# A change to a kernel

A Trainium2 kernel in raw Bass. Each change is traced through the code before it is run; then its result is given, and at the end why.

## The inputs

The reference program's inputs, by name, type and shape:

~~~text
x: float32 [64, 128, 512]
ctx_2048: float32 [64, 128, 512]
L0_attn_Wq: float32 [512, 512]
L0_attn_bq: float32 [512]
L0_attn_Wk: float32 [512, 512]
L0_attn_bk: float32 [512]
L0_attn_Wv: float32 [512, 512]
L0_attn_bv: float32 [512]
L0_attn_Wo: float32 [512, 512]
L0_attn_bo: float32 [512]
L0_xattn_Wi: float32 [1536, 16]
L0_xattn_bi: float32 [16]
L0_xattn_Wf: float32 [1536, 16]
L0_xattn_bf: float32 [16]
L0_xattn_ln_scale: float32 [512]
L0_ffn_select_weight: float32 [8, 512, 8]
L0_ffn_select_mean_diff: float32 [8, 512]
L0_ffn_imp_center: float32 [8]
L0_ffn_imp_slope: float32 [8]
L0_ffn_lora_update: float32 [8, 512, 8]
L0_ffn_lora_degen: float32 [8, 512, 8]
L0_ffn_bias_w: float32 [8, 512]
L0_ffn_debias_w: float32 [8, 512]
~~~

## The kernel

This version passes the check below. Parts that the changes do not touch are left out, as marked.

~~~python
from collections import namedtuple
from contextlib import ExitStack
import concourse.bass as bass
from concourse import mybir
ALU = mybir.AluOpType
ACT = mybir.ActivationFunctionType
AX_X = mybir.AxisListType.X
F32 = mybir.dt.float32
F32R = mybir.dt.float32r
BF16 = mybir.dt.bfloat16
P = 128
NT = 64
E = 512
CH = E // P
H = 16
D = E // H
HD = D + 1
G = 16
GW = 32 + H
NX = 8
NR = 8
NW = 2 * NX * NR + NX
NL = NX * NR + NX
LN_EPS = 1e-5
ML_EPS = 1e-6
LAGS = 6
PADS = 7
PEEL = 10
class Tile:
    def __init__(self, k, regs=None, dma=None, u=None):
        self.k, self.regs, self.dma, self.u = k, regs, dma, u
    def older(self, n):
        return Tile(self.k - n, self.regs, self.dma, self.u)
    def parity(self):
        return self.k % 2
    def real(self):
        return self.regs is not None or 0 <= self.k < NT
    def index(self):
        return self.k if self.u is None else self.u * 2 + self.k
def upto(tile, back=0):
    if tile.regs is None:
        return min(max(tile.k + 1 - back, 0), NT)
    return tile.regs[tile.k + 1 - back]
def upto_quarter(tile, j):
    if tile.regs is None:
        return 4 * tile.k + j + 1
    return tile.regs[("quarter", 4 * tile.k + j + 1)]
def landed(tile, pieces):
    if tile.dma is None:
        return 16 * pieces * (tile.k // 2 + 1)
    return tile.dma[(pieces, tile.k // 2 + 1)]
def stored(tile):
    return 16 * tile.k if tile.dma is None else tile.dma[("out", tile.k)]
def bass_decoder(nc, x, ctx, wq, wk, wv, wo, bqkv, bo, rope, ident, mask_l, mask_r, head_rows,
                 w_gate, b_gate, ln_scale, w_expert, debias, degen, expert_rows, out):
    with ExitStack() as stack:
        def sb(name, shape, dt=F32):
            return stack.enter_context(nc.sbuf_tensor(name, shape, dt))
        def sem(name):
            return stack.enter_context(nc.semaphore(name))
# ... lines 61 to 79 left out
        degen_sb = sb("degen_sb", [NL, E])
# ... lines 81 to 87 left out
        QT = sb("QT", [P, E])
        KT = sb("KT", [P, E])
        VT = sb("VT", [P, E])
        VG = sb("VG", [P, CH, P])
        neg_max = sb("neg_max", [P, 4, 4])
        ex = sb("ex", [P, 4, 4, 32])
        PT = sb("PT", [P, 4, 4, 32])
# ... lines 95 to 116 left out
        FM = sb("FM", [H, P])
# ... lines 118 to 121 left out
        m_dram = nc.dram_tensor("m_rows", (2, H, P), F32, kind="Internal").ap()
# ... lines 123 to 135 left out
        rs2 = sb("rs2", [P, 1])
        x2 = [sb(f"x2_{i}", [P, E]) for i in range(2)]
        rs2sq = sb("rs2sq", [P, 1])
        x2sq = [sb(f"x2sq{i}", [P, 1]) for i in range(2)]
# ... lines 140 to 146 left out
        f_s = sb("f_s", [P, NX])
        f_u = sb("f_u", [P, NX])
        f_v = sb("f_v", [P, NX])
        f_e = sb("f_e", [P, NX])
        f_e1 = sb("f_e1", [P, NX])
        gate = sb("gate", [P, NX])
        g_max = sb("g_max", [P, 1])
        g_key = sb("g_key", [P, NX])
        g_kmax = sb("g_kmax", [P, 1])
        g_rest = [sb(f"g_rest{i}", [P, 1]) for i in range(2)]
        L = sb("L", [P, NL])
        LT = sb("LT", [NL, P])
        y3 = [sb(f"y3_{i}", [P, E]) for i in range(2)]
        st3 = sb("st3", [P, 6])
        mv3 = sb("mv3", [P, 2])
        ve3 = sb("ve3", [P, 1])
        rs3 = sb("rs3", [P, 1])
        yo = sb("yo", [P, E])
        quad = stack.enter_context(nc.psum_tensor("quad", [P, 4, 512], F32))
        bank = {i: stack.enter_context(nc.psum_tensor(f"bank{i}", [P, 512], F32)) for i in range(4, 8)}
        once = """const_in w_in bias_step prod_set shift_ps scale_set
            shift_set pads_set high_set low_set center_set""".split()
        each = """xT_ps xhigh_sb xlow_sb q_ps k_ps v_ps QT_sb KT_sb VT_sb VG_ps VG_sb xres_sb
            S_ps max_sb sub_sb ex_sb sum_sb rec_sb exn_sb PT_sb
            O_ps Ohigh_sb Olow_sb proj_ps r1_sb st1_sb mv1_sb ve1_sb rs1_sb x1_sb
            x1T_ps x1T_sb cT_ps cT_sb c1_ps c1_sb gate_ps gs_sb gabs_sb gexp_sb gln_sb logf_sb
            Fs_sb a_sb M_sb FM_sb aT_ps acol_sb QK_ps H_ps Hs_sb sq_sb
            hn0_sb hn1_sb hn2_sb hnn_sb hvar_sb hve_sb hrs_sb y1_sb y2_sb r2_sb
            st2_sb mv2_sb ve2_sb rs2_sb x2_sb rs2sq_sb
            x2T_ps x2T_sb F_ps fz_sb fz2_sb fn1_sb fn2_sb fn3_sb fs_sb fu_sb fv_sb fe_sb fe1_sb
            gate_sb gmax_sb gkey_sb gkmax_sb oh_sb L_sb LT_ps LT_sb Y_ps y3_sb st3_sb mv3_sb
            ve3_sb rs3_sb yo_sb""".split()
        four = "Dx_sb Dm_sb C_sb".split()
        two = "x_in c_in r_in mb_in".split()
        semaphores = {n: sem(n) for n in once + each + ["y_out", "m_out"]}
        semaphores |= {n: [sem(f"{n}{j}") for j in range(4)] for n in four}
        semaphores |= {n: [sem(f"{n}{j}") for j in range(2)] for n in two}
        s = namedtuple("Semaphores", semaphores)(**semaphores)
        w_in = [[Dx[0][:, i].rearrange("p c n -> p (c n)") for i in range(CH)],
                [Dx[1][:, i].rearrange("p c n -> p (c n)") for i in range(CH)],
                [Mb[0][:, 4 * c:4 * c + 4, :].rearrange("p g n -> p (g n)") for c in range(CH)],
                [Mb[1][:, 4 * c:4 * c + 4, :].rearrange("p g n -> p (g n)") for c in range(CH)]]
        bias_in = [t[0:1, :] for t in (y3[0], y3[1], yo)]
        bias_rest = [t[0:1, :] for t in (x1[0], x1[1], x2[0])]
        consts = [
            *[(bias_in[n], bqkv[:, n * E:(n + 1) * E]) for n in range(3)], (bo_sb[:], bo.broadcast_to([P, E])), (id_sb[:], ident),
            (wg_sb[:], w_gate.rearrange("(m c p) n -> p m c n", p=P, c=CH)), (bg_sb[:], b_gate),
            (lns_sb[:], ln_scale.broadcast_to([P, E])), (wx_sb[:], w_expert.rearrange("(c p) n -> p c n", p=P)),
            (debias_sb[:], debias.rearrange("(c p) n -> p c n", p=P)), (degen_sb[:], degen),
            (xrow_sb[:], expert_rows.unsqueeze(0).broadcast_to([P, 3, NX])),
        ]
        CONST_IN = 16 * len(consts)
        def flat(t):
            return t[:].rearrange("p w v n -> p (w v n)")
        def chunks(t):
            return t[:].rearrange("p c n -> p (c n)")
        def edge(eng, t, *pairs):
            if t.regs is None:
                for semaphore, back in pairs:
                    eng.wait_ge(semaphore, upto(t, back))
        def steps(eng, step, stop=NT):
            for k in range(PEEL):
                step(Tile(k))
            with eng.Fori(PEEL // 2, stop // 2) as u:
                regs = {k: eng.snap(u * 2 + k) for k in range(-LAGS - 2, 3)}
                dma = {(n, k): eng.snap(u * (16 * n) + 16 * n * k) for n in (1, 4) for k in range(-1, 2)}
                dma |= {("out", k): eng.snap(u * 32 + 16 * k) for k in range(-LAGS, 2)}
                for k in range(2):
                    step(Tile(k, regs, dma, u))
            for k in range(stop, NT + LAGS):
                step(Tile(k))
# ... lines 218 to 220 left out
        def _(sp):
            for dst, src in consts:
                sp.dma_start(dst, src).then_inc(s.const_in, 16)
            def load_x(t):
                for w in range(4):
                    rows = xb[t.parity()][32 * w:32 * w + 32, :]
                    sp.dma_start(rows, x_v[t.index(), w]).then_inc(
                        s.x_in[t.parity()], 16)
            def load_res(t):
                sp.dma_start(xr[t.parity()][:], x[t.index()]).then_inc(s.r_in[t.parity()], 16)
            def load_ctx(t):
                sp.dma_start(cb[t.parity()][:], ctx[t.index()]).then_inc(s.c_in[t.parity()], 16)
            def store(t):
                sp.wait_ge(s.yo_sb, upto(t))
                sp.dma_start(out[t.index()], yo[:]).then_inc(s.y_out, 16)
            def spread_M(t):
                sp.wait_ge(s.M_sb, upto(t))
                edge(sp, t, (s.Dx_sb[3], 2))
                sp.dma_start(m_dram[t.parity()], M_row[:]).then_inc(s.m_out, 16)
                sp.wait_ge(s.m_out, stored(t.older(-1)))
                sp.dma_start(Mb[t.parity()][:], m_dram[t.parity()].unsqueeze(0).broadcast_to([P, H, P])).then_inc(
                    s.mb_in[t.parity()], 16)
# ... lines 243 to 249 left out
            def step(a):
# ... lines 251 to 254 left out
                if n1.real():
                    sp.wait_ge(s.cT_ps, upto(n1, 2))
                    load_ctx(n1)
                    sp.wait_ge(s.r1_sb, upto(n1, 2))
                    load_res(n1)
                if f.real():
# ... lines 261 to 266 left out
        def _(pe):
            mm = nc.tensor.matmul
            def transposes(dst, src):
                for c in range(CH):
                    last = nc.tensor.transpose(dst[:, c * P:(c + 1) * P], src[:, c * P:(c + 1) * P], id_sb[:])
                return last
            def bias(b, n):
                mm(bank[b][:], ones_bf[:], bias3[:, n * E:(n + 1) * E], start=True, stop=False)
            def product(b, high, low, n, first):
                for c in range(CH):
                    mm(bank[b][:], high[:, c, :], w_high[n][:, c, :], start=first and c == 0, stop=False)
                    mm(bank[b][:], high[:, c, :], w_low[n][:, c, :], start=False, stop=False)
                for c in range(CH):
                    last = mm(bank[b][:], low[:, c, :], w_high[n][:, c, :], start=False, stop=c == CH - 1)
                return last
            def p_xT(t):
                pe.wait_ge(s.x_in[t.parity()], landed(t, 4))
                edge(pe, t, (s.cT_sb, 1), (s.r1_sb, 2), (s.x1T_sb, 2))
                transposes(bank[5], xb[t.parity()]).then_inc(s.xT_ps, 1)
            def p_q(t):
                if t.k == 0 and t.regs is None:
                    pe.wait_ge(s.low_set, 4)
                pe.wait_ge(s.xlow_sb, upto(t))
                edge(pe, t, (s.xhigh_sb, 0), (s.VT_sb, 1), (s.VG_sb, 1), (s.fn1_sb, 5))
                bias(4, 0)
                product(4, x_high, x_low, 0, False).then_inc(s.q_ps, 1)
            def p_k(t):
                pe.wait_ge(s.x2T_sb, upto(t, 4))
                edge(pe, t, (s.xhigh_sb, 0), (s.xlow_sb, 0), (s.Hs_sb, 3), (s.acol_sb, 2), (s.y3_sb, 6), (s.LT_sb, 6))
                bias(6, 1)
                product(6, x_high, x_low, 1, False).then_inc(s.k_ps, 1)
            def p_v(t):
                edge(pe, t, (s.xhigh_sb, 0), (s.xlow_sb, 0), (s.VG_sb, 1), (s.QT_sb, 0), (s.fn1_sb, 4))
                bias(4, 2)
                product(4, x_high, x_low, 2, False).then_inc(s.v_ps, 1)
            def p_VG(t):
                pe.wait_ge(s.VT_sb, upto(t))
                edge(pe, t, (s.QT_sb, 0), (s.fn1_sb, 4))
                transposes(bank[4], VT).then_inc(s.VG_ps, 1)
            def a_S(t):
                for j in range(4):
                    pe.wait_ge(s.C_sb[j], upto(t, 2))
                edge(pe, t, (s.QT_sb, 0), (s.KT_sb, 0), (s.Ohigh_sb, 1), (s.Olow_sb, 1))
                for w in range(4):
                    mm(quad[:, w, 0:P], pair_l[:], pair_r[:], start=True, stop=True, skip_group_check=True)
                for v in range(4):
                    for c in range(4):
                        cols = slice(v * P + 32 * c, v * P + 32 * c + 32)
                        for w in range(4):
                            rows = slice(32 * w, 32 * w + 32)
                            last = mm(quad[32 * c:32 * c + 32, w, 32 * v:32 * v + 32], QT[rows, cols], KT[rows, cols],
                                      start=False, stop=True, skip_group_check=True, tile_position=(32 * w, 32 * c))
                last.then_inc(s.S_ps, 1)
            def a_O(t):
                pe.wait_ge(s.pads_set, PADS)
                pe.wait_ge(s.PT_sb, upto(t))
                pe.wait_ge(s.VG_sb, upto(t))
                edge(pe, t, (s.sub_sb, 0), *[(s.C_sb[j], 2) for j in range(4)])
                for v in range(4):
                    for w in range(4):
                        for c in range(4):
                            rows = slice(32 * c, 32 * c + 32)
                            last = mm(quad[32 * w:32 * w + 32, c, 32 * v:32 * v + 32], VG[rows, v, 32 * w:32 * w + 32],
                                      PT[rows, w, v, :], start=True, stop=True, skip_group_check=True,
                                      tile_position=(32 * c, 32 * w))
                last.then_inc(s.O_ps, 1)
            def a_proj(t):
                pe.wait_ge(s.Olow_sb, upto(t))
                edge(pe, t, (s.Ohigh_sb, 0), (s.cT_sb, 0), (s.xlow_sb, -1), (s.x1T_sb, 1))
                high = O_high[:].rearrange("p (c n) -> p c n", n=P)
                low = O_low[:].rearrange("p (c n) -> p c n", n=P)
                product(5, high, low, 3, True).then_inc(s.proj_ps, 1)
            def m_cT(t):
                pe.wait_ge(s.c_in[t.parity()], landed(t, 1))
                edge(pe, t, (s.xlow_sb, 0), (s.r1_sb, 1), (s.x1T_sb, 1))
                transposes(bank[5], cb[t.parity()]).then_inc(s.cT_ps, 1)
            def m_c1(t):
                edge(pe, t, (s.cT_sb, 0), (s.gs_sb, 0), (s.Hs_sb, 1))
                for c in range(CH):
                    last = mm(bank[7][:, c * P:(c + 1) * P], cT[t.parity()][:, c, :], center[:], start=True, stop=True)
                last.then_inc(s.c1_ps, 1)
            def m_x1T(t):
                pe.wait_ge(s.x1_sb, upto(t))
                edge(pe, t, (s.cT_sb, 0), (s.xlow_sb, -1), (s.r1_sb, 0))
                transposes(bank[5], x1[t.parity()]).then_inc(s.x1T_ps, 1)
            def m_gate(t):
                pe.wait_ge(s.x1T_sb, upto(t))
                edge(pe, t, (s.cT_sb, 0), (s.c1_sb, 1), (s.Hs_sb, 2))
                for n in range(CH):
                    mm(bank[7][0:GW, 0:P], wg_sb[:, 0, n, :], x1T[t.parity()][:, n, :], start=(n == 0), stop=False)
                for n in range(CH):
                    last = mm(bank[7][0:GW, 0:P], wg_ctx[:, n, :], cT[t.parity()][:, n, :], start=False,
                              stop=(n == CH - 1))
                last.then_inc(s.gate_ps, 1)
            def m_aT(t):
                pe.wait_ge(s.pads_set, PADS)
                pe.wait_ge(s.FM_sb, upto(t))
                pe.wait_ge(s.Hs_sb, upto(t, 1))
                edge(pe, t, (s.y3_sb, 5), (s.x2T_sb, 3), (s.KT_sb, -1), (s.LT_sb, 4))
                nc.tensor.transpose(bank[6][:, 0:H], a_row[:], id_sb[0:H, 0:H])
                nc.tensor.transpose(bank[6][:, H:2 * H], FM[:], id_sb[0:H, 0:H]).then_inc(s.aT_ps, 1)
            def m_QK(t):
                for j in range(3):
                    pe.wait_ge(s.Dm_sb[j], upto(t))
                edge(pe, t, (s.x1T_sb, 0), (s.cT_sb, 0), (s.sub_sb, -1), (s.Ohigh_sb, -1), (s.Olow_sb, -1))
                for n in range(CH):
                    for j in range(4):
                        rows = slice(32 * j, 32 * j + 32)
                        last = mm(quad[:, j, n * P:(n + 1) * P], cT[t.parity()][rows, n, :], x1T[t.parity()][rows, n, :],
                                  start=True, stop=True)
                last.then_inc(s.QK_ps, 1)
            def m_H(t):
                pe.wait_ge(s.LT_sb, upto(t, 3))
                for j in range(4):
                    pe.wait_ge(s.C_sb[j], upto(t))
                edge(pe, t, (s.c1_sb, 0), (s.acol_sb, 0), (s.y3_sb, 4), (s.x2T_sb, 2), (s.KT_sb, -2), (s.gs_sb, -1))
                for h in range(H):
                    last = mm(bank[6 + h // 8][:, (h % 8) * HD:(h % 8 + 1) * HD], Dx[t.parity()][:, h % 4, h // 4, :],
                              c1[:, h, :], start=True, stop=True)
                last.then_inc(s.H_ps, 1)
            def x_x2T(t):
                pe.wait_ge(s.x2_sb, upto(t))
                edge(pe, t, (s.Hs_sb, -1), (s.acol_sb, -2), (s.y3_sb, 2), (s.KT_sb, -3), (s.LT_sb, 2))
                transposes(bank[6], x2[t.parity()]).then_inc(s.x2T_ps, 1)
            def x_F(t):
                pe.wait_ge(s.x2T_sb, upto(t))
                pe.wait_ge(s.QT_sb, upto(t, -4))
                edge(pe, t, (s.VT_sb, -3), (s.VG_sb, -3))
                for c in range(CH):
                    last = mm(bank[4][:, 0:NW], x2T[:, c, :], wx_sb[:, c, :], start=(c == 0), stop=(c == CH - 1))
                last.then_inc(s.F_ps, 1)
            def x_LT(t):
                pe.wait_ge(s.L_sb, upto(t))
                pe.wait_ge(s.KT_sb, upto(t, -5))
                edge(pe, t, (s.Hs_sb, -2), (s.acol_sb, -3), (s.y3_sb, 1), (s.x2T_sb, -1))
                nc.tensor.transpose(bank[6][0:NL, 0:P], L[:], id_sb[:]).then_inc(s.LT_ps, 1)
            def x_Y(t):
                pe.wait_ge(s.acol_sb, upto(t, -4))
                edge(pe, t, (s.LT_sb, 0), (s.Hs_sb, -3), (s.x2T_sb, -1), (s.KT_sb, -5))
                mm(bank[6][:], LT[:], degen_sb[:], start=True, stop=True).then_inc(s.Y_ps, 1)
            pe.wait_ge(s.const_in, CONST_IN)
            pe.wait_ge(s.prod_set, 3)
            pe.wait_ge(s.pads_set, PADS)
            for c in range(CH):
                last = mm(bank[4][:, 0:NW], ones_f[:], wx_prod[:, c, :], start=(c == 0), stop=(c == CH - 1))
            last.then_inc(s.shift_ps, 1)
            pe.wait_ge(s.shift_set, 1)
            pe.wait_ge(s.bias_step, 15)
            pe.wait_ge(s.center_set, 11)
            def step(a):
                b, c, d, e, f, g = [a.older(n) for n in range(1, 7)]
                if c.real():
                    m_gate(c)
                if b.real():
                    a_S(b)
                if d.real():
                    m_H(d)
                if b.real():
                    p_v(b)
                    m_cT(b)
                if c.real():
                    m_aT(c)
                    m_c1(c)
                if b.real():
                    p_VG(b)
                if g.real():
                    x_Y(g)
                if a.real():
                    p_xT(a)
                if b.real():
                    a_O(b)
                if e.real():
                    x_x2T(e)
                if a.real():
                    p_q(a)
                if b.real():
                    a_proj(b)
                if a.real():
                    p_k(a)
                if c.real():
                    m_QK(c)
# ... lines 448 to 455 left out
        def _(act):
            go = nc.scalar.activation
            def p_xT(t):
                act.wait_ge(s.xT_ps, upto(t))
                edge(act, t, (s.q_ps, 1), (s.k_ps, 1), (s.v_ps, 1))
                go(chunks(x_high), bank[5][:], ACT.Copy).then_inc(s.xhigh_sb, 1)
            def p_VG(t):
                act.wait_ge(s.VG_ps, upto(t))
                edge(act, t, (s.O_ps, 1))
                go(chunks(VG), bank[4][:], ACT.Copy).then_inc(s.VG_sb, 1)
            def a_exp(t):
                act.wait_ge(s.sub_sb, upto(t))
                edge(act, t, (s.sum_sb, 1), (s.PT_sb, 1))
                go(flat(ex), flat(ex), ACT.Exp).then_inc(s.ex_sb, 1)
            def a_O(t):
                act.wait_ge(s.O_ps, upto(t))
                edge(act, t, (s.proj_ps, 1))
                go(O_high[:].rearrange("p (g c n) -> p c g n", c=4, n=2),
                   quad[:, :, 0:P].rearrange("p c (g n) -> p c g n", n=2), ACT.Copy).then_inc(s.Ohigh_sb, 1)
            def m_cT(t):
                act.wait_ge(s.cT_ps, upto(t))
                edge(act, t, (s.c1_ps, 2), (s.gate_ps, 2), (s.QK_ps, 2))
                go(chunks(cT[t.parity()]), bank[5][:], ACT.Copy).then_inc(s.cT_sb, 1)
            def m_c1(t):
                act.wait_ge(s.c1_ps, upto(t))
                edge(act, t, (s.H_ps, 1))
                go(c1[:, :, 0:D], bank[7][:].rearrange("p (h d) -> p h d", d=D), ACT.Copy).then_inc(s.c1_sb, 1)
            def m_x1T(t):
                act.wait_ge(s.x1T_ps, upto(t))
                edge(act, t, (s.gate_ps, 2), (s.QK_ps, 2))
                go(chunks(x1T[t.parity()]), bank[5][:], ACT.Copy).then_inc(s.x1T_sb, 1)
            def m_gs(t):
                act.wait_ge(s.gate_ps, upto(t))
                edge(act, t, (s.gabs_sb, 1), (s.logf_sb, 1), (s.a_sb, 1))
                go(gs[:], bank[7][0:GW, 0:P], ACT.Identity, bias=bg_sb[:]).then_inc(s.gs_sb, 1)
            def m_softplus(t):
                act.wait_ge(s.gabs_sb, upto(t))
                go(g_exp[32:GW, :], g_abs[32:GW, :], ACT.Exp).then_inc(s.gexp_sb, 1)
                act.wait_ge(s.gexp_sb, upto(t))
                edge(act, t, (s.logf_sb, 1))
                go(g_ln[32:GW, :], g_exp[32:GW, :], ACT.Ln, bias=1.0).then_inc(s.gln_sb, 1)
            def m_acol(t):
                act.wait_ge(s.aT_ps, upto(t))
                edge(act, t, (s.hn0_sb, 2))
                go(a_col[t.parity()][:], bank[6][:, 0:H], ACT.Copy)
                go(eFM[t.parity()][:], bank[6][:, H:2 * H], ACT.Exp, scale=-1.0).then_inc(s.acol_sb, 1)
            def m_Dx(t, j):
                if j == 2:
                    act.wait_ge(s.mb_in[t.parity()], landed(t, 1))
                    act.wait_ge(s.acol_sb, upto(t))
                    act.wait_ge(s.H_ps, upto(t, 2))
                for n in range(CH):
                    h = 4 * n + j
                    last = go(Dx[t.parity()][:, j, n, :], Mb[t.parity()][:, h, :], ACT.Exp,
                              bias=a_col[t.parity()][:, h:h + 1], scale=-1.0)
                last.then_inc(s.Dx_sb[j], 1)
            def m_Hs(t):
                act.wait_ge(s.H_ps, upto(t))
                edge(act, t, (s.hn1_sb, 1), (s.y1_sb, 1))
                for m in range(2):
                    last = go(Hs[:, 8 * m:8 * m + 8, :], bank[6 + m][:, 0:8 * HD].rearrange("p (h d) -> p h d", d=HD),
                              ACT.Copy)
                last.then_inc(s.Hs_sb, 1)
            def r_sq(t):
                act.wait_ge(s.Hs_sb, upto(t))
                edge(act, t, (s.hvar_sb, 1))
                go(sq[:], Hs[:, :, 0:D], ACT.Square).then_inc(s.sq_sb, 1)
            def x_x2T(t):
                act.wait_ge(s.x2T_ps, upto(t))
                edge(act, t, (s.F_ps, 1))
                go(chunks(x2T), bank[6][:], ACT.Copy).then_inc(s.x2T_sb, 1)
            def x_exp(t):
                act.wait_ge(s.fv_sb, upto(t))
                edge(act, t, (s.fe1_sb, 1))
                go(f_e[:], f_v[:], ACT.Exp, scale=-1.0).then_inc(s.fe_sb, 1)
            def x_LT(t):
                act.wait_ge(s.LT_ps, upto(t))
                edge(act, t, (s.Y_ps, 1))
                go(LT[:], bank[6][0:NL, 0:P], ACT.Copy).then_inc(s.LT_sb, 1)
            nc.scalar.preload_act_table_set("natural_log_exp_and_others")
            act.wait_ge(s.const_in, CONST_IN)
            act.wait_ge(s.w_in, 16 * 4 * CH)
            act.wait_ge(s.scale_set, 1)
            for n in range(4):
                for c in range(CH):
                    last = go(w_high[n][:, c, :], w_in[n][c], ACT.Copy)
                last.then_inc(s.high_set, 1)
            act.wait_ge(s.low_set, 4)
            act.wait_ge(s.pads_set, PADS)
            def step(a):
                b, c, d, e, f = [a.older(n) for n in range(1, 6)]
                if d.real():
                    r_sq(d)
                if f.real():
                    x_exp(f)
                if b.real():
                    m_cT(b)
                if c.real():
                    m_acol(c)
                if b.real():
                    p_VG(b)
                if a.real():
                    p_xT(a)
                if b.real():
                    a_O(b)
                if c.real():
                    m_c1(c)
                    m_Dx(c, 2)
                    m_Dx(c, 0)
                    m_Dx(c, 1)
                if e.real():
                    x_x2T(e)
                if c.real():
                    m_Dx(c, 3)
                if b.real():
                    m_x1T(b)
                    m_gs(b)
                    m_softplus(b)
                if f.real():
                    x_LT(f)
                if a.real():
                    a_exp(a)
                if c.real():
                    m_Hs(c)
            steps(act, step)
        @block.gpsimd
        def _(pool):
            tt = nc.gpsimd.tensor_tensor
            def p_xres(t):
                pool.wait_ge(s.r_in[t.parity()], landed(t, 1))
                pool.wait_ge(s.r1_sb, upto(t, 2))
                tt(xr[t.parity()][:], xr[t.parity()][:], bo_sb[:], ALU.add).then_inc(s.xres_sb, 1)
            def a_scale(t):
                pool.wait_ge(s.rec_sb, upto(t))
                tt(ex[:], ex[:], w_rec[:].unsqueeze(3).broadcast_to([P, 4, 4, 32]), ALU.mult).then_inc(s.exn_sb, 1)
            def m_mask(t, j):
                pool.wait_ge(s.pads_set, PADS)
                pool.wait_ge(s.Dx_sb[j], upto(t))
                nc.gpsimd.affine_select(Dx[t.parity()][:, j], Dx[t.parity()][:, j], compare_op=ALU.is_ge, fill=0.0, base=0,
                                        pattern=[[0, CH], [1, P]],
                                        channel_multiplier=-1).then_inc(s.Dm_sb[j], 1)
            def r_pow(t):
                pool.wait_ge(s.hve_sb, upto(t))
                edge(pool, t, (s.y1_sb, 1))
                tt(h_rs[:], h_ve[:], half_neg[:], ALU.pow).then_inc(s.hrs_sb, 1)
            def r_y2(t):
                pool.wait_ge(s.y1_sb, upto(t))
                tt(r2[:], r2[:], lns_sb[:], ALU.mult).then_inc(s.y2_sb, 1)
            def r_r2(t):
                pool.wait_ge(s.y2_sb, upto(t))
                edge(pool, t, (s.x1_sb, 0))
                tt(r2[:], r2[:], x1[t.parity()][:], ALU.add).then_inc(s.r2_sb, 1)
            def rsqrt(t, ve, rs, ve_sem, rs_sem, used):
                pool.wait_ge(ve_sem, upto(t))
                edge(pool, t, (used, 1))
                tt(rs[:], ve[:], half_neg[:, 0:1], ALU.pow).then_inc(rs_sem, 1)
            pool.wait_ge(s.const_in, CONST_IN)
            nc.gpsimd.memset(half_neg[:], -0.5).then_inc(s.pads_set, 1)
            nc.gpsimd.memset(c1[:], 1.0).then_inc(s.pads_set, 1)
            tt(wg_ctx[:], wg_sb[:, 1], wg_sb[:, 2], ALU.add).then_inc(s.pads_set, 1)
            pool.wait_ge(s.pads_set, PADS)
            pool.wait_ge(s.high_set, 4)
# ... lines 618 to 647 left out
        def _(dve):
# ... lines 649 to 652 left out
            def turn(dst, b):
                return nc.vector.transpose(dst[:].rearrange("p (g h n) -> p h g n", h=H, n=2), bank[b][:])
            def p_QT(t):
                dve.wait_ge(s.q_ps, upto(t))
                edge(dve, t, (s.S_ps, 1))
                turn(QT, 4).then_inc(s.QT_sb, 1)
            def p_KT(t):
                dve.wait_ge(s.k_ps, upto(t))
                edge(dve, t, (s.S_ps, 1))
                turn(KT, 6).then_inc(s.KT_sb, 1)
            def p_VT(t):
                dve.wait_ge(s.v_ps, upto(t))
                edge(dve, t, (s.VG_ps, 1))
                turn(VT, 4).then_inc(s.VT_sb, 1)
            def p_low(t):
                dve.wait_ge(s.xhigh_sb, upto(t))
                edge(dve, t, (s.q_ps, 1), (s.k_ps, 1), (s.v_ps, 1))
                tt(chunks(x_low), bank[5][:], chunks(x_high), ALU.subtract).then_inc(s.xlow_sb, 1)
            scores = quad[:, :, 0:P].rearrange("p w (v n) -> p w v n", n=32)
            def a_max(t):
                dve.wait_ge(s.S_ps, upto(t))
                red(neg_max[:], scores, AX_X, ALU.max, negate=True).then_inc(s.max_sb, 1)
            def a_sub(t):
                dve.wait_ge(s.max_sb, upto(t))
                edge(dve, t, (s.PT_sb, 1))
                tt(ex[:], scores, neg_max[:].unsqueeze(3).broadcast_to([P, 4, 4, 32]), ALU.add).then_inc(s.sub_sb, 1)
            def a_sum(t):
                dve.wait_ge(s.ex_sb, upto(t))
                red(w_sum[:], ex[:], AX_X, ALU.add).then_inc(s.sum_sb, 1)
            def a_rec(t):
                dve.wait_ge(s.sum_sb, upto(t))
                edge(dve, t, (s.exn_sb, 1))
                nc.vector.reciprocal(w_rec[:], w_sum[:]).then_inc(s.rec_sb, 1)
            def a_PT(t):
                dve.wait_ge(s.exn_sb, upto(t))
                edge(dve, t, (s.O_ps, 1))
                nc.vector.transpose(flat(PT), flat(ex)).then_inc(s.PT_sb, 1)
            def a_low(t):
                dve.wait_ge(s.Ohigh_sb, upto(t))
                edge(dve, t, (s.proj_ps, 1))
                tt(O_low[:].rearrange("p (g c n) -> p c g n", c=4, n=2),
                   quad[:, :, 0:P].rearrange("p c (g n) -> p c g n", n=2),
                   O_high[:].rearrange("p (g c n) -> p c g n", c=4, n=2), ALU.subtract).then_inc(s.Olow_sb, 1)
            def norm_stats(t, r, st, mv, ve, st_sem, mv_sem, ve_sem):
                edge(dve, t, (ve_sem, 1))
                nc.vector.bn_stats(st[:], r[:]).then_inc(st_sem, 1)
                dve.wait_ge(s.pads_set, PADS)
                dve.wait_ge(st_sem, upto(t))
                nc.vector.bn_aggr(mv[:], st[:]).then_inc(mv_sem, 1)
                dve.wait_ge(mv_sem, upto(t))
                ts(ve[:], mv[:, 1:2], LN_EPS, None, ALU.add).then_inc(ve_sem, 1)
            def a_r1(t):
                dve.wait_ge(s.proj_ps, upto(t))
                dve.wait_ge(s.xres_sb, upto(t))
                tt(r1[:], bank[5][:], xr[t.parity()][:], ALU.add).then_inc(s.r1_sb, 1)
            def a_stats(t):
                dve.wait_ge(s.r1_sb, upto(t))
                edge(dve, t, (s.rs1_sb, 1))
                norm_stats(t, r1, st1, mv1, ve1, s.st1_sb, s.mv1_sb, s.ve1_sb)
            def a_x1(t):
                dve.wait_ge(s.rs1_sb, upto(t))
                edge(dve, t, (s.r2_sb, 2), (s.x1T_ps, 2))
                ts(x1[t.parity()][:], r1[:], mv1[:, 0:1], rs1[:], ALU.subtract, ALU.mult).then_inc(s.x1_sb, 1)
            def m_abs(t):
                dve.wait_ge(s.gs_sb, upto(t))
                edge(dve, t, (s.gexp_sb, 1))
                stt(out=g_abs[32:GW, :], in0=gs[32:GW, :], scalar=-1.0, in1=gs[32:GW, :], op0=ALU.mult,
                    op1=ALU.min).then_inc(s.gabs_sb, 1)
            def m_scan(t):
# ... lines 722 to 725 left out
                nc.vector.tensor_tensor_scan(Fs[:], log_f[:], zeros[:], 0.0, ALU.add,
                                             ALU.add).then_inc(s.Fs_sb, 1)
                dve.wait_ge(s.Fs_sb, upto(t))
                edge(dve, t, (s.aT_ps, 1))
# ... lines 730 to 735 left out
                dve.wait_ge(s.M_sb, upto(t))
                tt(FM[:], Fs[:], M_row[:], ALU.add).then_inc(s.FM_sb, 1)
            def m_C(t, j):
                dve.wait_ge(s.QK_ps, upto(t))
                dve.wait_ge(s.Dm_sb[j], upto(t))
                stt(out=Dx[t.parity()][:, j], in0=quad[:, j, :].rearrange("p (c n) -> p c n", n=P),
                    scalar=float(D) ** -0.5, in1=Dx[t.parity()][:, j], op0=ALU.mult, op1=ALU.mult).then_inc(s.C_sb[j], 1)
            def r_norm(t):
                dve.wait_ge(s.Hs_sb, upto(t))
                dve.wait_ge(s.acol_sb, upto(t))
                stt(out=h_n0[:], in0=Hs[:, :, D], scalar=-1.0, in1=eFM[t.parity()][:], op0=ALU.mult,
                    op1=ALU.max).then_inc(s.hn0_sb, 1)
                dve.wait_ge(s.hn0_sb, upto(t))
                tt(h_n1[:], Hs[:, :, D], h_n0[:], ALU.max).then_inc(s.hn1_sb, 1)
                dve.wait_ge(s.hn1_sb, upto(t))
                ts(h_n2[:], h_n1[:], ML_EPS, 1e18, ALU.add, ALU.min).then_inc(s.hn2_sb, 1)
                dve.wait_ge(s.hn2_sb, upto(t))
                stt(out=h_nn[:], in0=h_n2[:], scalar=ML_EPS, in1=h_n2[:], op0=ALU.mult, op1=ALU.mult).then_inc(s.hnn_sb, 1)
            def r_var(t):
                dve.wait_ge(s.sq_sb, upto(t))
                red(h_var[:], sq[:], AX_X, ALU.add).then_inc(s.hvar_sb, 1)
                dve.wait_ge(s.hvar_sb, upto(t))
                dve.wait_ge(s.hnn_sb, upto(t))
                edge(dve, t, (s.hrs_sb, 1))
                stt(out=h_ve[:], in0=h_var[:], scalar=1.0 / D, in1=h_nn[:], op0=ALU.mult, op1=ALU.add).then_inc(s.hve_sb, 1)
            def r_y(t):
                dve.wait_ge(s.hrs_sb, upto(t))
                dve.wait_ge(s.x2_sb, upto(t, 1))
                tt(r2[:].rearrange("p (h d) -> p h d", d=D), Hs[:, :, 0:D],
                   h_rs[:].unsqueeze(2).broadcast_to([P, H, D]), ALU.mult).then_inc(s.y1_sb, 1)
            def r_stats(t):
                dve.wait_ge(s.r2_sb, upto(t))
                edge(dve, t, (s.rs2_sb, 1))
                norm_stats(t, r2, st2, mv2, ve2, s.st2_sb, s.mv2_sb, s.ve2_sb)
            def r_x2(t):
                dve.wait_ge(s.rs2_sb, upto(t))
                tt(rs2sq[:], rs2[:], rs2[:], ALU.mult).then_inc(s.rs2sq_sb, 1)
                dve.wait_ge(s.y3_sb, upto(t, 2))
                edge(dve, t, (s.x2T_ps, 2))
                ts(x2[t.parity()][:], r2[:], mv2[:, 0:1], rs2[:], ALU.subtract, ALU.mult)
                dve.wait_ge(s.rs2sq_sb, upto(t))
                ts(x2sq[t.parity()][:], mv2[:, 1:2], rs2sq[:], float(E), ALU.mult, ALU.mult).then_inc(s.x2_sb, 1)
            nw = NX * NR
            def x_shift(t):
                dve.wait_ge(s.F_ps, upto(t))
                edge(dve, t, (s.L_sb, 1), (s.fn2_sb, 1))
                tt(fz[:], bank[4][:, 0:2 * nw], wx_shift[:, 0:2 * nw], ALU.subtract).then_inc(s.fz_sb, 1)
                stt(out=f_n1[:], in0=bank[4][:, 2 * nw:NW], scalar=-2.0, in1=wx_shift[:, 2 * nw:NW],
                    op0=ALU.mult, op1=ALU.add).then_inc(s.fn1_sb, 1)
            def x_choose(t):
                dve.wait_ge(s.fz_sb, upto(t))
                tt(fz2[:], fz[:, 0:nw].rearrange("p (n r) -> p n r", r=NR),
                   fz[:, 0:nw].rearrange("p (n r) -> p n r", r=NR), ALU.mult).then_inc(s.fz2_sb, 1)
                dve.wait_ge(s.fn1_sb, upto(t))
                dve.wait_ge(s.x2_sb, upto(t))
                ts(f_n2[:], f_n1[:], x2sq[t.parity()][:], None, ALU.add).then_inc(s.fn2_sb, 1)
                dve.wait_ge(s.fz2_sb, upto(t))
                red(f_sc[:], fz2[:], AX_X, ALU.add)
                dve.wait_ge(s.fn2_sb, upto(t))
                nc.vector.reciprocal(f_n3[:], f_n2[:]).then_inc(s.fn3_sb, 1)
                dve.wait_ge(s.fn3_sb, upto(t))
                tt(f_s[:], f_sc[:], f_n3[:], ALU.mult).then_inc(s.fs_sb, 1)
                dve.wait_ge(s.fs_sb, upto(t))
                tt(f_u[:], f_s[:], xrow_sb[:, 0, :], ALU.subtract).then_inc(s.fu_sb, 1)
                dve.wait_ge(s.fu_sb, upto(t))
                edge(dve, t, (s.fe_sb, 1))
                tt(f_v[:], f_u[:], xrow_sb[:, 1, :], ALU.mult).then_inc(s.fv_sb, 1)
            def x_gate(t):
                dve.wait_ge(s.fe_sb, upto(t))
                ts(f_e1[:], f_e[:], 1.0, None, ALU.add).then_inc(s.fe1_sb, 1)
                dve.wait_ge(s.fe1_sb, upto(t))
                nc.vector.reciprocal(gate[:], f_e1[:]).then_inc(s.gate_sb, 1)
                dve.wait_ge(s.gate_sb, upto(t))
                red(g_max[:], gate[:], AX_X, ALU.max).then_inc(s.gmax_sb, 1)
                dve.wait_ge(s.gmax_sb, upto(t))
                stt(out=g_key[:], in0=gate[:], scalar=g_max[:], in1=xrow_sb[:, 2, :], op0=ALU.is_equal,
                    op1=ALU.mult).then_inc(s.gkey_sb, 1)
                edge(dve, t, (s.y3_sb, 2))
                ts(g_rest[t.parity()][:], g_max[:], -1.0, 2.0, ALU.mult, ALU.add)
                dve.wait_ge(s.gkey_sb, upto(t))
                red(g_kmax[:], g_key[:], AX_X, ALU.max).then_inc(s.gkmax_sb, 1)
                dve.wait_ge(s.gkmax_sb, upto(t))
                edge(dve, t, (s.LT_ps, 1))
                ts(L[:, nw:NL], g_key[:], g_kmax[:], g_max[:], ALU.is_equal, ALU.mult).then_inc(s.oh_sb, 1)
                dve.wait_ge(s.oh_sb, upto(t))
                tt(L[:, 0:nw].rearrange("p (n r) -> p n r", r=NR),
                   fz[:, nw:2 * nw].rearrange("p (n r) -> p n r", r=NR),
                   L[:, nw:NL].unsqueeze(2).broadcast_to([P, NX, NR]), ALU.mult).then_inc(s.L_sb, 1)
            def x_y3(t):
                dve.wait_ge(s.Y_ps, upto(t))
                dve.wait_ge(s.x2_sb, upto(t))
                edge(dve, t, (s.yo_sb, 2))
                stt(out=y3[t.parity()][:], in0=x2[t.parity()][:], scalar=g_rest[t.parity()][:], in1=bank[6][:],
                    op0=ALU.mult, op1=ALU.add).then_inc(s.y3_sb, 1)
            def x_stats(t):
                dve.wait_ge(s.y3_sb, upto(t))
                edge(dve, t, (s.rs3_sb, 1))
                norm_stats(t, y3[t.parity()], st3, mv3, ve3, s.st3_sb, s.mv3_sb, s.ve3_sb)
            def x_yo(t):
                dve.wait_ge(s.rs3_sb, upto(t))
                dve.wait_ge(s.y_out, stored(t))
                ts(yo[:], y3[t.parity()][:], mv3[:, 0:1], rs3[:], ALU.subtract, ALU.mult).then_inc(s.yo_sb, 1)
            nc.vector.memset(bias3[:], 0.0)
            nc.vector.memset(zeros[:], 0.0).then_inc(s.pads_set, 1)
            nc.vector.memset(ones_f[:], 1.0).then_inc(s.pads_set, 1)
            nc.vector.memset(ones_bf[:], 1.0).then_inc(s.pads_set, 1)
# ... lines 842 to 853 left out
            dve.wait_ge(s.center_set, 11)
            tt(center[:], center[:], id_sb[:], ALU.add).then_inc(s.pads_set, 1)
            dve.wait_ge(s.w_in, 16 * 4 * CH)
            for c in range(CH):
                ts(w_in[0][c], w_in[0][c], float(D) ** -0.5, None, ALU.mult)
            ts(bias_in[0], bias_in[0], float(D) ** -0.5, None, ALU.mult).then_inc(s.scale_set, 1)
            dve.wait_ge(s.scale_set, 1)
            for n in range(3):
# ... lines 862 to 870 left out
            for c in range(CH):
                middle = wx_sb[:, c, 2 * nw:NW]
                tt(wx_prod[:, c, 0:nw].rearrange("p (n r) -> p n r", r=NR),
                   wx_sb[:, c, 0:nw].rearrange("p (n r) -> p n r", r=NR),
                   middle.unsqueeze(2).broadcast_to([P, NX, NR]), ALU.mult)
                last = tt(wx_prod[:, c, nw:2 * nw].rearrange("p (n r) -> p n r", r=NR),
                          wx_sb[:, c, nw:2 * nw].rearrange("p (n r) -> p n r", r=NR),
                          debias_sb[:, c, :].unsqueeze(2).broadcast_to([P, NX, NR]), ALU.mult)
            last.then_inc(s.prod_set, 1)
            tt(wx_prod[:, :, 2 * nw:NW], wx_sb[:, :, 2 * nw:NW], wx_sb[:, :, 2 * nw:NW],
               ALU.mult).then_inc(s.prod_set, 2)
            dve.wait_ge(s.shift_ps, 1)
            nc.vector.tensor_copy(wx_shift[:], bank[4][:, 0:NW]).then_inc(s.shift_set, 1)
# ... lines 884 to 889 left out
            def step(a):
# ... lines 891 to 894 left out
                if f.real():
                    x_choose(f)
                if b.real():
                    a_sum(b)
                    a_rec(b)
                if d.real():
                    r_norm(d)
                if b.real():
                    p_VT(b)
                    a_PT(b)
                if d.real():
                    r_var(d)
                if g.real():
                    x_y3(g)
                if a.real():
                    p_low(a)
                if e.real():
                    r_x2(e)
                if g.real():
                    x_stats(g)
                if b.real():
                    a_low(b)
                if d.real():
                    r_y(d)
                if f.real():
                    x_gate(f)
                if a.real():
                    p_QT(a)
                if b.real():
                    a_r1(b)
# ... lines 925 to 942 left out
def kernel(**inputs):
# ... lines 944 to 953 left out
    cos2, sin2 = np.concatenate([cos, cos], 1), np.concatenate([-sin, sin], 1)
    scale = D ** -0.5
    rope = np.stack([cos2 * scale, sin2 * scale, cos2, sin2], 1).astype(np.float32)
    row_i, col_i = np.arange(P) % 8, np.arange(4 * P) % 8
    mask_l, mask_r = np.zeros((P, P)), np.zeros((P, 4 * P))
# ... lines 959 to 965 left out
    def flat(a):
        return a.transpose(1, 0, 2).reshape(E, NX * NR)
    def gate_rows(a_i, a_f):
        rows = np.zeros((GW, a_i.shape[1]), a_i.dtype)
        rows[0:H], rows[32:GW] = a_i, a_f
        return rows
# ... lines 972 to 992 left out
    for name, a in arrays.items():
        a = np.ascontiguousarray(a)
        ins[f"in_{name}"] = a
        args[name] = nc.dram_tensor(f"in_{name}", a.shape, mybir.dt.from_np(a.dtype), kind="ExternalInput").ap()
    out = nc.dram_tensor("out_dram", (NT, P, E), F32, kind="ExternalOutput").ap()
# ... lines 998 to 1000 left out
~~~

## The check

Each version is built for the chip and then run in the instruction-level simulator with its race detector on. The run must end, and the outputs must be finite and agree with the reference within bounds. A version can fail by a data race, a semaphore race, a deadlock, NaN or inf, wrong values, a read of memory that it has not written, or a refusal by the build. The simulator fills memory that was never written with NaN and refuses most reads of bytes that still belong to an earlier tile. The race detector takes semaphore waits and drains, with what follows from them, as order. Queue order serves between TensorE's matmuls and transposes, except in the row-tile case below; on another engine it does not order a compute instruction's write after an earlier compute instruction's read, whatever the distance. It also counts as data races, when nothing orders them, two engines on one PSUM bank and 32-partition quadrant, reads included; two matmuls from different row tiles of one tiling mode into one bank and quadrant; and two Pool instructions in which different Q7 cores both read or both write the same 16 partitions, the cores being counted from each operand's start partition. A wait on an engine's compute instruction covers its earlier compute instructions. Most reads of SBUF or PSUM bytes last written under another tensor's name are refused, padding included.

## Change 1, to the kernel above

~~~diff
--- before.py
+++ after.py
@@ -156,6 +156,7 @@
         g_rest = [sb(f"g_rest{i}", [P, 1]) for i in range(2)]
         L = sb("L", [P, NL])
         LT = sb("LT", [NL, P])
+        x2r = sb("x2r", [P, E])
         y3 = [sb(f"y3_{i}", [P, E]) for i in range(2)]
         st3 = sb("st3", [P, 6])
         mv3 = sb("mv3", [P, 2])
@@ -175,7 +176,7 @@
             st2_sb mv2_sb ve2_sb rs2_sb x2_sb rs2sq_sb
             x2T_ps x2T_sb F_ps fz_sb fz2_sb fn1_sb fn2_sb fn3_sb fs_sb fu_sb fv_sb fe_sb fe1_sb
             gate_sb gmax_sb gkey_sb gkmax_sb oh_sb L_sb LT_ps LT_sb Y_ps y3_sb st3_sb mv3_sb
-            ve3_sb rs3_sb yo_sb""".split()
+            ve3_sb rs3_sb yo_sb x2r_sb grest_sb""".split()
         four = "Dx_sb Dm_sb C_sb".split()
         two = "x_in c_in r_in mb_in".split()
         semaphores = {n: sem(n) for n in once + each + ["y_out", "m_out"]}
@@ -281,7 +282,8 @@
                 return last
             def p_xT(t):
                 pe.wait_ge(s.x_in[t.parity()], landed(t, 4))
-                edge(pe, t, (s.cT_sb, 1), (s.r1_sb, 2), (s.x1T_sb, 2))
+                pe.wait_ge(s.cT_sb, upto(t, 1))
+                edge(pe, t, (s.r1_sb, 2), (s.x1T_sb, 2))
                 transposes(bank[5], xb[t.parity()]).then_inc(s.xT_ps, 1)
             def p_q(t):
                 if t.k == 0 and t.regs is None:
@@ -341,7 +343,7 @@
                 edge(pe, t, (s.xlow_sb, 0), (s.r1_sb, 1), (s.x1T_sb, 1))
                 transposes(bank[5], cb[t.parity()]).then_inc(s.cT_ps, 1)
             def m_c1(t):
-                edge(pe, t, (s.cT_sb, 0), (s.gs_sb, 0), (s.Hs_sb, 1))
+                edge(pe, t, (s.cT_sb, 0), (s.gs_sb, 0), (s.Hs_sb, 1), (s.y3_sb, 5))
                 for c in range(CH):
                     last = mm(bank[7][:, c * P:(c + 1) * P], cT[t.parity()][:, c, :], center[:], start=True, stop=True)
                 last.then_inc(s.c1_ps, 1)
@@ -350,6 +352,7 @@
                 edge(pe, t, (s.cT_sb, 0), (s.xlow_sb, -1), (s.r1_sb, 0))
                 transposes(bank[5], x1[t.parity()]).then_inc(s.x1T_ps, 1)
             def m_gate(t):
+                pe.wait_ge(s.y3_sb, upto(t, 5))
                 pe.wait_ge(s.x1T_sb, upto(t))
                 edge(pe, t, (s.cT_sb, 0), (s.c1_sb, 1), (s.Hs_sb, 2))
                 for n in range(CH):
@@ -386,7 +389,8 @@
                 last.then_inc(s.H_ps, 1)
             def x_x2T(t):
                 pe.wait_ge(s.x2_sb, upto(t))
-                edge(pe, t, (s.Hs_sb, -1), (s.acol_sb, -2), (s.y3_sb, 2), (s.KT_sb, -3), (s.LT_sb, 2))
+                pe.wait_ge(s.acol_sb, upto(t, -2))
+                edge(pe, t, (s.Hs_sb, -1), (s.KT_sb, -3), (s.LT_sb, 2))
                 transposes(bank[6], x2[t.parity()]).then_inc(s.x2T_ps, 1)
             def x_F(t):
                 pe.wait_ge(s.x2T_sb, upto(t))
@@ -401,9 +405,9 @@
                 edge(pe, t, (s.Hs_sb, -2), (s.acol_sb, -3), (s.y3_sb, 1), (s.x2T_sb, -1))
                 nc.tensor.transpose(bank[6][0:NL, 0:P], L[:], id_sb[:]).then_inc(s.LT_ps, 1)
             def x_Y(t):
-                pe.wait_ge(s.acol_sb, upto(t, -4))
-                edge(pe, t, (s.LT_sb, 0), (s.Hs_sb, -3), (s.x2T_sb, -1), (s.KT_sb, -5))
-                mm(bank[6][:], LT[:], degen_sb[:], start=True, stop=True).then_inc(s.Y_ps, 1)
+                pe.wait_ge(s.c1_sb, upto(t, -4))
+                edge(pe, t, (s.LT_sb, 0), (s.Hs_sb, -3), (s.gs_sb, -4))
+                mm(bank[7][:], LT[:], degen_sb[:], start=True, stop=True).then_inc(s.Y_ps, 1)
             pe.wait_ge(s.const_in, CONST_IN)
             pe.wait_ge(s.prod_set, 3)
             pe.wait_ge(s.pads_set, PADS)
@@ -429,10 +433,10 @@
                     m_c1(c)
                 if b.real():
                     p_VG(b)
+                if a.real():
+                    p_xT(a)
                 if g.real():
                     x_Y(g)
-                if a.real():
-                    p_xT(a)
                 if b.real():
                     a_O(b)
                 if e.real():
@@ -532,6 +536,10 @@
                 act.wait_ge(s.LT_ps, upto(t))
                 edge(act, t, (s.Y_ps, 1))
                 go(LT[:], bank[6][0:NL, 0:P], ACT.Copy).then_inc(s.LT_sb, 1)
+            def x_rest(t):
+                act.wait_ge(s.grest_sb, upto(t))
+                edge(act, t, (s.x2_sb, 0), (s.y3_sb, 1))
+                go(x2r[:], x2[t.parity()][:], ACT.Copy, scale=g_rest[t.parity()][:]).then_inc(s.x2r_sb, 1)
             nc.scalar.preload_act_table_set("natural_log_exp_and_others")
             act.wait_ge(s.const_in, CONST_IN)
             act.wait_ge(s.w_in, 16 * 4 * CH)
@@ -552,6 +560,8 @@
                     m_cT(b)
                 if c.real():
                     m_acol(c)
+                if c.real():
+                    m_c1(c)
                 if b.real():
                     p_VG(b)
                 if a.real():
@@ -559,7 +569,6 @@
                 if b.real():
                     a_O(b)
                 if c.real():
-                    m_c1(c)
                     m_Dx(c, 2)
                     m_Dx(c, 0)
                     m_Dx(c, 1)
@@ -573,6 +582,7 @@
                     m_softplus(b)
                 if f.real():
                     x_LT(f)
+                    x_rest(f)
                 if a.real():
                     a_exp(a)
                 if c.real():
@@ -770,8 +780,8 @@
             def r_x2(t):
                 dve.wait_ge(s.rs2_sb, upto(t))
                 tt(rs2sq[:], rs2[:], rs2[:], ALU.mult).then_inc(s.rs2sq_sb, 1)
-                dve.wait_ge(s.y3_sb, upto(t, 2))
-                edge(dve, t, (s.x2T_ps, 2))
+                dve.wait_ge(s.x2r_sb, upto(t, 2))
+                edge(dve, t, (s.x2T_ps, 2), (s.fn2_sb, 2))
                 ts(x2[t.parity()][:], r2[:], mv2[:, 0:1], rs2[:], ALU.subtract, ALU.mult)
                 dve.wait_ge(s.rs2sq_sb, upto(t))
                 ts(x2sq[t.parity()][:], mv2[:, 1:2], rs2sq[:], float(E), ALU.mult, ALU.mult).then_inc(s.x2_sb, 1)
@@ -810,8 +820,8 @@
                 dve.wait_ge(s.gmax_sb, upto(t))
                 stt(out=g_key[:], in0=gate[:], scalar=g_max[:], in1=xrow_sb[:, 2, :], op0=ALU.is_equal,
                     op1=ALU.mult).then_inc(s.gkey_sb, 1)
-                edge(dve, t, (s.y3_sb, 2))
-                ts(g_rest[t.parity()][:], g_max[:], -1.0, 2.0, ALU.mult, ALU.add)
+                edge(dve, t, (s.x2r_sb, 2))
+                ts(g_rest[t.parity()][:], g_max[:], -1.0, 2.0, ALU.mult, ALU.add).then_inc(s.grest_sb, 1)
                 dve.wait_ge(s.gkey_sb, upto(t))
                 red(g_kmax[:], g_key[:], AX_X, ALU.max).then_inc(s.gkmax_sb, 1)
                 dve.wait_ge(s.gkmax_sb, upto(t))
@@ -823,10 +833,9 @@
                    L[:, nw:NL].unsqueeze(2).broadcast_to([P, NX, NR]), ALU.mult).then_inc(s.L_sb, 1)
             def x_y3(t):
                 dve.wait_ge(s.Y_ps, upto(t))
-                dve.wait_ge(s.x2_sb, upto(t))
+                dve.wait_ge(s.x2r_sb, upto(t))
                 edge(dve, t, (s.yo_sb, 2))
-                stt(out=y3[t.parity()][:], in0=x2[t.parity()][:], scalar=g_rest[t.parity()][:], in1=bank[6][:],
-                    op0=ALU.mult, op1=ALU.add).then_inc(s.y3_sb, 1)
+                tt(y3[t.parity()][:], bank[7][:], x2r[:], ALU.add).then_inc(s.y3_sb, 1)
             def x_stats(t):
                 dve.wait_ge(s.y3_sb, upto(t))
                 edge(dve, t, (s.rs3_sb, 1))
@@ -904,12 +913,12 @@
                     a_PT(b)
                 if d.real():
                     r_var(d)
+                if e.real():
+                    r_x2(e)
                 if g.real():
                     x_y3(g)
                 if a.real():
                     p_low(a)
-                if e.real():
-                    r_x2(e)
                 if g.real():
                     x_stats(g)
                 if b.real():
~~~

### Trace

1. The diff, hunk by hunk.
- New SBUF tensor `x2r` [128, 512] fp32, 2 KiB per partition.
- New semaphores `x2r_sb`, `grest_sb`.
- PE `p_xT`: the `cT_sb` order becomes a real wait on every trip.
- PE `m_c1`: edge on `y3_sb` back 5.
- PE `m_gate`: real wait on `y3_sb` back 5.
- PE `x_x2T`: real wait on `acol_sb` -2; the y3 edge goes.
- PE `x_Y`: writes bank 7 instead of 6, waits `c1_sb` -4.
- PE step: `p_xT(a)` ahead of `x_Y(g)`.
- ACT: new `x_rest`; `m_c1(c)` moves ahead of `p_VG(b)`; `x_rest(f)` follows `x_LT(f)`.
- DVE `r_x2`: waits `x2r_sb` back 2, edge `fn2_sb`.
- DVE `x_gate`: `g_rest` now increments `grest_sb`.
- DVE `x_y3`: becomes bank 7 + `x2r`.
- DVE step: `r_x2(e)` moves ahead of `x_y3(g)` and `p_low(a)`.

2. Resources. The names in `each` rise from 96 to 98; with 11 once, 2, 12 and 8 that makes 131 semaphores, under the 256 on the core of the Trainium skill's overview, of which some are reserved. Loop keys: `x_Y` uses k = -6, -5 plus 5, giving -1, 0. `m_gate` uses -2, -1 minus 4, giving -6, -5. `r_x2` uses -5, -4. All lie in range(-8, 3). Growth of 2 KiB is small, and the total cannot be formed.

3. Operands. `x_y3` has one PSUM and one SBUF input on VectorE, starting at partition 0. `x_rest` reads `x2` and a [128,1] SBUF scale on ScalarE, an ordinary ACTIVATE operand. `mm(bank[7][:], LT[:], degen_sb[:], start=True, ...)` fills exactly one 2 KiB bank. Nothing illegal there.

4. Is bank 7 free when `x_Y(g)` writes? At PE step a=20: g=14, c=18, d=17. The wait is `upto(14,-4)` = 19, so c1 of tile 18 has been read. ACT issued `m_gs(18)` and `m_Hs(17)` in its step 19, ahead of `m_c1(18)` in step 20, and a wait covers the engine's earlier instructions. So the gate, H and c1 readers are finished. In the tail, at a=66: g=60, c not real, `m_H(63)` has just written bank 7. The edge `(s.Hs_sb, -3)` gives upto 64, so `Hs(63)` is finished. That side is ordered.

5. Is Y read before the next bank 7 write? After `x_Y(14)` at step 20 comes `m_gate(19)` at step 21: `upto(19,5)` = 15, so y3 of tile 14 is complete. `m_H` and `m_c1` follow it on the same queue. In the tail at a=66 there is no `m_gate`; `m_H(63)` has edge `(s.y3_sb, 4)`, value 60, which is y3(59), the last Y. At a=67 `x_Y(61)` follows `x_Y(60)` with only H, c1, LT and gs waits. Is y3(60) ordered? `x_LT(61)` on PE is earlier, since `LT_sb(61)` needs it. It carries edge `(s.y3_sb, 1)` = 61, covering y3(60). Closed by that edge.

6. Bank 6 without Y. At a=20 `x_x2T(16)` follows `m_aT(18)`; `upto(16,-2)` = 19 covers acol(18), and ACT's `Hs(17)` and `LT_sb(14)` lie before acol(18). The old wait inside `x_Y` is thus replaced. `p_k(20)` still waits `x2T_sb` ≥ 17, which lies behind all of that. KT(19): C of a later tile and QT/KT waits are untouched, and `x_LT` waits `KT_sb` at -5 on every trip, so KT(19) is waited in step 19.

7. Bank 5 for `p_xT(20)`: the wait `cT_sb` ≥ 20 covers cT(19). ACT's x1T(18) is in its step 19, earlier. r1(18) is covered because `m_x1T(18)` on PE waited `x1_sb`, which follows r1. `x_high` written next by ACT needs q, k, v of tile 19: those matmuls precede `p_xT(20)` on PE, so `xT_ps` covers them.

8. ACT `m_c1(c)` moved. It waits `c1_ps(c)`, and PE's `m_H(d)`, the last reader of `c1`, is ahead of `m_c1(c)` in PE's step, so the overwrite is ordered. `LT` used by `x_Y(14)`: written in ACT step 19, covered by c1_sb(18). `LT` rewritten by `x_LT(15)`: it waits `LT_ps(15)`. The lines placing PE `x_LT` are left out, but it cannot stand ahead of `x_Y(g)` without moving from unchanged text after `m_QK`; all earlier calls are printed.

9. `x2r`. ACT writes tile f=15 at step 20 after `grest_sb` ≥ 16. The prior reader is `x_y3(14)`, in DVE step 20 ahead of `x_gate(15)`, so the wait covers that read. `x_y3(14)` itself waits `x2r_sb` ≥ 15, raised in ACT step 19. Each value is written before its first read. x2(15) is an older DVE write than grest(15).

10. `r_x2(16)` overwrites `x2[0]` and `x2sq[0]`. Readers of tile 14: `x_rest(14)`, waited directly by `x2r_sb` ≥ 15; the PE transpose, which precedes LT_ps(14), waited by ACT before `x_rest(14)`; and fn2(14) on DVE. Queue order would not serve for the last, but ACT waited grest(14), which follows fn2(14), so x2r_sb brings it back. `g_rest[t.parity()]` for tile 15 had its reader at tile 13, waited through `x_y3(13)`.

11. Could the orders deadlock? DVE step 20: `r_x2(16)` needs `rs2_sb(16)`, from ve2 of an earlier DVE step through Pool, and x2r(14), from ACT step 19. Pool's step is left out. The moved calls, `x_y3` and `p_low`, feed no Pool input directly: Pool waits neither `y3_sb` nor `xlow_sb`. The ve3 producer `x_stats(g)` already stood after `r_x2`. Dx 2, 0, 1 on ACT need `O_ps(19)`, and PE reaches `a_O(19)` through c1_sb(18), cT_sb(19) and PT(19), none of which waits x2(16), y3(14) or xlow(20).

12. PE `m_gate(19)` at step 21 needs y3(14), DVE step 20. Printed DVE work ahead of it: `x_choose(15)`, `a_sum(19)`, `a_rec(19)`, `r_norm(17)` on Hs(17), VT(19), PT(19), `r_var(17)` on sq(17), x2(16). The v, H and S producers are in PE step 20 or earlier, so no loop closes. ACT `x_rest(15)` needs `g_rest`, written by `x_gate(15)`, whose L was already required by `x_LT(15)` just before. ACT `m_c1(18)` needs PE `m_c1(18)`, issued before any PE wait on c1_sb(18).

13. First trips: `upto` clamps to 0 for `m_gate(0..4)` and `r_x2(0..1)`. `x_Y(0)` at step 6 waits c1_sb ≥ 5, tiles 0 to 4, and PE's `m_c1(4)` is in step 6 ahead of it. Consistent.

14. Weighing. The arithmetic is the same sum, far from any bound. The riskiest new access is `x_Y` into bank 7 next to gate, c1 and H; it is closed by `c1_sb` -4 before it and by `m_gate`'s y3 wait after it, with `x_LT` and `m_H` edges in the tail. Remaining doubt sits in the left-out step lines. The forecast is a pass.

Verdict before the run: it passes the check (chance of passing: 88 in 100).

### Result

The version passed the check. It also gave the right result on a Trainium2 chip.

## Why change 1 passed

A near version failed with a data race:

~~~text
PsumBankConflict: PSUM bank conflict (core 0): PE WRITE(bank6) and the earlier DVE READ(bank6) both use PSUM bank 6, partitions 0-31, and nothing orders them: the earlier instruction is DVE instruction #500 and engine PE is only synchronized with DVE instructions through #499.
Prior Instruction I-7302 : DVE TensorTensor wait:S[x2r_sb]>=R[DVE_tmp_7294] out=[dt.float32@y3_0_set:[[512, 128], [1, 512]]] in=[dt.float32@bank6_set:[[512, 128], [1, 512]], dt.float32@x2r_set:[[512, 128], [1, 512]]] op=AluOpType.add  update:S[y3_sb]++1
[cut]
~~~

From that version to this one (the hunks that bear on the fault; 5 others are left out):

~~~diff
--- before.py
+++ after.py
@@ -352,4 +353,5 @@
                 transposes(bank[5], x1[t.parity()]).then_inc(s.x1T_ps, 1)
             def m_gate(t):
+                pe.wait_ge(s.y3_sb, upto(t, 5))
                 pe.wait_ge(s.x1T_sb, upto(t))
                 edge(pe, t, (s.cT_sb, 0), (s.c1_sb, 1), (s.Hs_sb, 2))
@@ -388,5 +390,6 @@
             def x_x2T(t):
                 pe.wait_ge(s.x2_sb, upto(t))
-                edge(pe, t, (s.Hs_sb, -1), (s.acol_sb, -2), (s.y3_sb, 2), (s.KT_sb, -3), (s.LT_sb, 2))
+                pe.wait_ge(s.acol_sb, upto(t, -2))
+                edge(pe, t, (s.Hs_sb, -1), (s.KT_sb, -3), (s.LT_sb, 2))
                 transposes(bank[6], x2[t.parity()]).then_inc(s.x2T_ps, 1)
             def x_F(t):
@@ -403,7 +406,7 @@
                 nc.tensor.transpose(bank[6][0:NL, 0:P], L[:], id_sb[:]).then_inc(s.LT_ps, 1)
             def x_Y(t):
-                pe.wait_ge(s.acol_sb, upto(t, -4))
-                edge(pe, t, (s.LT_sb, 0), (s.Hs_sb, -3), (s.x2T_sb, -1), (s.KT_sb, -5))
-                mm(bank[6][:], LT[:], degen_sb[:], start=True, stop=True).then_inc(s.Y_ps, 1)
+                pe.wait_ge(s.c1_sb, upto(t, -4))
+                edge(pe, t, (s.LT_sb, 0), (s.Hs_sb, -3), (s.gs_sb, -4))
+                mm(bank[7][:], LT[:], degen_sb[:], start=True, stop=True).then_inc(s.Y_ps, 1)
             pe.wait_ge(s.const_in, CONST_IN)
             pe.wait_ge(s.prod_set, 3)
@@ -832,5 +836,5 @@
                 dve.wait_ge(s.x2r_sb, upto(t))
                 edge(dve, t, (s.yo_sb, 2))
-                tt(y3[t.parity()][:], bank[6][:], x2r[:], ALU.add).then_inc(s.y3_sb, 1)
+                tt(y3[t.parity()][:], bank[7][:], x2r[:], ALU.add).then_inc(s.y3_sb, 1)
             def x_stats(t):
                 dve.wait_ge(s.y3_sb, upto(t))
~~~

The change puts `r_x2(e)` ahead of `x_y3(g)` on VectorE, so `x2_sb` no longer covers the read of Y. In the near version Y was in bank 6. In the loop `x_x2T(16)` waited for `x2_sb` ≥ 17, and its `(s.y3_sb, 2)` was an edge, which emits nothing there. The message fits: the DVE read at #500 is `x_y3`, its wait is on a register, and PE is ordered only through #499, likely the `x2sq` write that raises `x2_sb`. The PE write is not named; likely it is `x_x2T`.

Here Y goes to bank 7, and `x_y3` no longer reads bank 6. In the loop the next writer of bank 7 is `m_gate`, where `pe.wait_ge(s.y3_sb, upto(t, 5))` is a real wait: for tile 19 it asks for 15, so y3(14) has finished, and `m_H` and `m_c1` follow on the TensorE queue. Before Y, `c1_sb` ≥ 19 covers c1(18) and, earlier on ScalarE, gs(18) and Hs(17). The wait on `acol_sb` that left `x_Y` is made good by real waits in `p_xT` and `x_x2T`.

The rule comes from the check and the message: two engines on one bank and quadrant need a wait between them. The Trainium skill's PSUM page makes it a chip hazard too.

The trace in hindsight. Steps 4 and 5 decided it: bank 7 is free before `x_Y(14)` by `c1_sb` ≥ 19, and kept after it by `m_gate(19)` with `y3_sb` ≥ 15. Step 6 closed bank 6, though it did not say that moving `r_x2` had taken y3 out of what `x2_sb` covers. Step 7 left out the bank 5 read by `p_low(19)`; `p_q(19)`, with its real wait on `xlow_sb`, closes it. Steps 6 and 8 rested on the unprinted place of `x_LT` on TensorE, and step 11 on Pool's order and the unprinted call of `r_stats`. The pass settles the deadlock doubt in the simulator, and the chip run gave the right result.

To carry over. When an instruction that raises a semaphore is moved ahead of a PSUM read on the same engine, recheck each wait that covered that read only through that semaphore, above all in loop trips where `edge` emits nothing.
